# A change to a kernel

A Trainium2 kernel in raw Bass. Each change is traced through the code before it is run; then its result is given, and at the end why.

## The inputs

From the reference program:

~~~python
kernel_name = 'mk_vit_tower_cls_d1_tok_img256_r4_7a7680'
~~~

The reference program's inputs, by name, type and shape:

~~~text
x: float32 [8, 64, 64, 64]
cls_tok: float32 [1, 1, 64]
L0_tok_conv1_w: float32 [16, 64]
L0_tok_conv1_b: float32 [16]
L0_tok_bn_gamma: float32 [16]
L0_tok_bn_beta: float32 [16]
L0_tok_bn_mean: float32 [16]
L0_tok_bn_var: float32 [16]
L0_tok_conv2_w: float32 [9, 16]
L0_tok_conv2_b: float32 [9]
L0_attn_W_Q: float32 [64, 64]
L0_attn_W_K: float32 [64, 64]
L0_attn_W_V: float32 [64, 64]
L0_ffn_attention_mask: float32 [8, 1, 1, 1024]
L0_ffn_wr: float32 [64, 1]
L0_ffn_br: float32 [1]
L0_ffn_w1: float32 [64, 256]
L0_ffn_b1: float32 [256]
L0_ffn_w2: float32 [256, 64]
L0_ffn_b2: float32 [64]
~~~

## The kernel

This version passes the check below. Parts that the changes do not touch are left out, as marked.

~~~python
from contextlib import ExitStack
import concourse.bass as bass
import numpy as np
from concourse import mybir
B, C, H, W = 8, 64, 64, 64
NPAIR = B // 2
CR = C // 4
TAPS = 9
SEQ = C * H + 1
D = W
CH = C * H // 128
HID = 4 * D
GAMMA = 0.96875
# ... lines 14 to 16 left out
HS, WS = 5, 16
WB = W // WS
NG = -(-H // HS)
PR, PC = HS + 2, WS + 2
YROW = CR + 1
ROWS_PER_CONV = 512 // W
# ... lines 23 to 36 stand in the diff
    return at
NCONST = _layout()
def small_constants():
    c = np.zeros((128, NCONST), np.float32)
    def put(name, rows, a):
        s, e = CONST[name]
        c[:rows, s:e] = a.reshape(rows, e - s)
# ... lines 44 to 50 left out
        for rw in range(3):
# ... lines 52 to 55 left out
    sel = np.zeros((27, 3, PR * PC))
    for r in range(PR):
        for s in range(PC):
            for h in range(HS):
                for w in range(WS):
                    tm[r * PC + s, h, w] = 0 <= r - h <= 2 and 0 <= s - w <= 2
            for rh in range(3):
                for rw in range(3):
# ... lines 64 to 69 stand in the diff
        for rw in range(3):
            for k in range(CR):
                sp[k, 64 * u + rw * YROW + k] = 1
            one[64 * u + rw * YROW + CR] = 1
# ... lines 74 to 79 left out
def position_tables():
# ... lines 81 to 90 left out
    for trig in (np.cos(ang), np.sin(ang)):
        t = np.stack([trig * q, trig * k], axis=1)
        out.append(t.reshape(CH, 128, 64).transpose(1, 0, 2))
# ... lines 94 to 99 stand in the diff
        def sb(name, shape, dt=fp32):
            return ctx.enter_context(nc.sbuf_tensor(name, shape, dt))
        def sem(name):
            return ctx.enter_context(nc.semaphore(name))
        h_dram = nc.dram_tensor("h_scratch", [B, C * H * W], fp32, kind="Internal").ap()
        cst = sb("cst", [128, NCONST])
        def const(name, rows=128):
            s, e = CONST[name]
            return cst[0:rows, s:e]
        cos_t = sb("cos_t", [128, CH, 64])
        sin_t = sb("sin_t", [128, CH, 64])
        wqkv = sb("wqkv", [128, 3, D])
        wqk_bd = sb("wqk_bd", [128, 2, 2, 2, 32])
# ... lines 113 to 130 stand in the diff
        y_raw = scores
        y3 = sb("y3", [128, H, W])
        patch = sb("patch", [128, 2, WB, 128])
        taps = sb("taps", [128, 2, 2, HS, W])
        strip = sb("strip", [128, 4, HS, W])
        X = sb("X", [128, 2, CH, D])
        xn = sb("xn", [128, CH, 2, D])
        base = sb("base", [128, 2, CH, D])
        yraw = sb("yraw", [128, 2, CH, D])
        xT = sb("xT", [128, CH, 128])
        sq = sb("sq", [128, CH, D])
        st = sb("st", [128, 5, CH])
        terms = sb("terms", [128, 4, 512])
        t1, t2 = terms[:, 0:2, :], terms[:, 2:4, :]
        qk = sb("qk", [128, 2, 512])
        V = sb("V", [128, VRING, 2, 128])
        QKT = sb("QKT", [128, QRING, 2, 2, 128])
# ... lines 148 to 160 stand in the diff
        hi = sb("hi", [128, 2, COLS])
# ... lines 162 to 168 stand in the diff
        wsel = sb("wsel", [128, 2, COLS])
        rank = sb("rank", [128, 2, COLS])
        pa = ctx.enter_context(nc.psum_tensor("pa", [128, 2, 512], fp32))
        pv = ctx.enter_context(nc.psum_tensor("pv", [128, 512], fp32))
# ... lines 173 to 183 stand in the diff
        s_app, s_strd = sem("involution_done"), sem("strip_ready")
        s_sum, s_mean, s_cent, s_sq, s_ss, s_var, s_rstd, s_norm = (sem("ln_" + n) for n in (
            "sum", "mean", "centred", "squared", "square_sum", "variance", "rstd", "normed"))
        s_base = sem("base_ready")
        s_xt, s_xte = sem("tokens_transposed"), sem("xT_ready")
        s_qkv, s_rot, s_qk, s_v = sem("qkv_done"), sem("rotated"), sem("qk_ready"), sem("v_ready")
        s_tr, s_qkt, s_u, s_state = sem("qk_transposed"), sem("qkt_ready"), sem("kv_done"), sem("state_ready")
        s_sc, s_ret, s_o, s_h2 = sem("scores_done"), sem("ret_ready"), sem("retention_done"), sem("h2_ready")
        s_w, s_wt = sem("router_done"), sem("router_read")
        s_cmp, s_cnt, s_chain = sem("count_asked"), sem("count_done"), sem("router_step")
        s_hid, s_gelu, s_y, s_yev = sem("hidden_done"), sem("gelu_done"), sem("ffn_done"), sem("ffn_read")
# ... lines 195 to 199 left out
        def wait(eng, s, j, per_pair, n):
            reg, add = j
            n += add * per_pair
            if isinstance(reg, int):
                if reg * per_pair + n > 0:
                    eng.wait_ge(s, 1 + reg * per_pair + n)
            else:
                eng.wait_ge(s, reg * per_pair + (1 + max(n, 0)))
        def pair(j):
# ... lines 209 to 215 stand in the diff
        def walk(eng, first, retention, involution, ffn):
            first()
            with eng.Fori(0, NPAIR - 1) as i:
# ... lines 219 to 224 left out
        def _(sp):
            loads = [0]
            def load(dst, src):
                loads[0] += 1
                sp.dma_start(dst, src).then_inc(s_load, 16)
# ... lines 230 to 235 left out
            def store_strips(j):
                for g in range(NG):
                    nh = rows(g)
                    wait(sp, s_strd, j, NG, g + 1)
                    dst = h_dram[bass.ds(pair(j) * 2, 2), :].rearrange("b (c n) -> (b c) n", c=C)
                    sp.dma_start(dst[:, g * HS * W:(g * HS + nh) * W],
                                 strip[:, g % 4, 0:nh, :].rearrange("p h w -> p (h w)")).then_inc(s_strip[g % 4], 16)
            def load_tokens(j):
                for n in range(4):
                    per = 16 * len(range(n, NG, 4))
                    wait(sp, s_strip[n], j, per, per)
                wait(sp, s_base, j, 2, 0)
                for u in range(2):
                    src = h_dram[bass.ds(pair(j) * 2 + u, 1), :].rearrange("a (c l d) -> l (a c) d", l=128, d=D)
                    for c0 in range(0, CH, CH // 2):
                        sp.dma_start(X[:, u, c0:c0 + CH // 2, :], src[:, c0:c0 + CH // 2, :]).then_inc(s_xl, 16)
            def store_result(j):
                for u in range(2):
# ... lines 254 to 279 stand in the diff
            assert 16 * loads[0] == N_SETUP_LOADS
            load_image((0, 0), (1,))
            for n, tab in enumerate((cos_t, sin_t)):
                sp.dma_start(tab[:, :, :], tables[n, :, :, :]).then_inc(s_tab, 16)
# ... lines 284 to 296 left out
        def _(pool):
            def y3_masks(j):
                for n in range(NCONV):
                    wait(pool, s_yraw, j, NCONV, n + 1)
                    r0 = n * ROWS_PER_CONV
                    nc.gpsimd.tensor_tensor(
# ... lines 303 to 305 left out
                        ALU.mult).then_inc(s_y3, 1)
            def centre(j, kind, u):
                wait(pool, s_mean, j, 4, 2 * kind + u + 1)
                wait(pool, s_xt, j, 2 * NFILL, NFILL * kind)
# ... lines 310 to 319 stand in the diff
                                        ALU.mult).then_inc(s_norm, 1)
            def layer_norm(j, kind):
                for u in range(2):
                    centre(j, kind, u)
                    normalise(j, kind, u)
# ... lines 325 to 341 stand in the diff
                    wait(pool, s_u, j, NSLOT, t - 1)
                    o, a, b = (v[:, t % 2, :].rearrange("p (f e n) -> p f e n", e=2, n=32) for v in (qk, t1, t2))
                    nc.gpsimd.tensor_tensor(o[:, :, 0, :], a[:, :, 0, :], b[:, :, 0, :], ALU.subtract)
                    nc.gpsimd.tensor_tensor(o[:, :, 1, :], a[:, :, 1, :], b[:, :, 1, :], ALU.add).then_inc(s_qk, 1)
# ... lines 346 to 352 stand in the diff
                    nc.gpsimd.tensor_tensor(base[:, u, :, :], X[:, u, :, :], xn[:, :, u, :],
                                            ALU.add).then_inc(s_base, 1)
# ... lines 355 to 357 left out
            def ffn(j, more):
                if more:
                    layer_norm((j[0], j[1] + 1), 0)
                for u in range(2):
                    wait(pool, s_yev, j, NQ, NQ)
# ... lines 363 to 367 left out
        def _(act):
# ... lines 369 to 413 left out
            def retention(j):
                read_transposes(j, 0)
                for k in range(NSLOT + 1):
                    if not isinstance(j[0], int) and k % 8 >= 2 and k % 8 < 2 + WB:
                        cut_image((j[0], j[1] + 1), k // 8, k % 8 - 2)
                    if k < NSLOT:
                        wait(act, s_qkv, j, NSLOT, k + 1)
                        wait(act, s_o, j, NSLOT, k - VRING + 1)
                        nc.scalar.activation(V[:, k % VRING, :, :].rearrange("p c d -> p (c d)"),
                                             pv[:, 0:256], ACT.Copy).then_inc(s_v, 1)
                    if k >= 1:
# ... lines 425 to 427 left out
                        nc.scalar.activation(QKT[:, t % QRING, :, :, :].rearrange("p c a l -> p (c a l)"),
                                             pt[:, :], ACT.Copy).then_inc(s_qkt, 1)
                if isinstance(j[0], int) and j[0] == NPAIR - 1:
                    for u in range(2):
                        square(j, 1, u)
            def ffn(j, more):
# ... lines 434 to 468 stand in the diff
        @block.vector
        def _(dve):
            def ln_mean(j, kind, u):
                n = 2 * kind + u
                if kind == 0:
                    wait(dve, s_xl, j, 64, 64)
                else:
                    wait(dve, s_h2, j, NSLOT, NSLOT)
                wait(dve, s_cent, j, 4, n)
                nc.vector.tensor_reduce(st[:, 0, :], X[:, u, :, :], AX.X, ALU.add).then_inc(s_sum, 1)
                wait(dve, s_sum, j, 4, n + 1)
                nc.vector.tensor_scalar(st[:, 1, :], st[:, 0, :], 1.0 / D, None, ALU.mult).then_inc(s_mean, 1)
            def ln_var(j, kind, u):
                n = 2 * kind + u
                wait(dve, s_sq, j, 4, n + 1)
                nc.vector.tensor_reduce(st[:, 2, :], sq[:, :, :], AX.X, ALU.add).then_inc(s_ss, 1)
# ... lines 485 to 494 stand in the diff
                wait(dve, s_gen, j, 2 * NG, 2 * g + u + 1)
                wait(dve, s_app, j, NG, g - 1)
                shape = [K, nh, WB, WS]
                nc.vector.tensor_tensor(
# ... lines 499 to 501 left out
                    ALU.mult).then_inc(s_taps, 1)
            def involution(j):
                for g in range(NG):
                    for u in range(2):
# ... lines 506 to 540 stand in the diff
                after(n + 1)
                nc.vector.tensor_scalar(cst1[:, 1:2], cst1[:, 0:1], 1.0 / D, None, ALU.mult).then_inc(s_setup, 1)
                after(n + 2)
                nc.vector.tensor_scalar(dst, src, cst1[:, 1:2], None, ALU.subtract).then_inc(s_setup, 1)
                after(n + 3)
                nc.vector.scalar_tensor_tensor(ctmp, dst, 1.0, dst, ALU.mult, ALU.mult,
                                               accum_out=cst1[:, 0:1]).then_inc(s_setup, 1)
                after(n + 4)
# ... lines 549 to 581 stand in the diff
                wait(dve, s_qkv, j, NSLOT, t + 1)
                wait(dve, s_qk, j, NSLOT, t - 1)
                ch = slice(2 * t, 2 * t + 2)
# ... lines 585 to 595 left out
            def states(j, t):
                wait(dve, s_u, j, NSLOT, t + 1)
                wait(dve, s_o, j, NSLOT, t - 3)
                for c in range(2):
                    ch = 2 * t + c
                    wait(dve, s_state, j, CH + 1, ch + 1)
                    for u in range(2):
                        r = slice(64 * u, 64 * u + 64)
                        last = nc.vector.scalar_tensor_tensor(P[r, ch % PRING, u, :], P[r, (ch - 1) % PRING, u, :],
# ... lines 605 to 644 left out
            def ffn(j, more):
                n = [0]
                def link(ins):
                    n[0] += 1
                    ins.then_inc(s_chain, 1)
                    wait(dve, s_chain, j, NCHAIN, n[0])
                asked = [0]
# ... lines 652 to 658 stand in the diff
                    return pt[:, 2 * (asked[0] % 2):2 * (asked[0] % 2) + 2]
                def search(vals):
# ... lines 661 to 680 left out
                valid = const("valid").rearrange("p (u c) -> p u c", u=2)
# ... lines 682 to 684 left out
                bc = cand[:, :].unsqueeze(2).broadcast_to([128, 2, COLS])
# ... lines 686 to 688 left out
                link(nc.vector.scalar_tensor_tensor(lo[:, :, :], cmp2[:, :, :], 70000.0, lo[:, :, :], ALU.mult, ALU.add))
                link(nc.vector.memset(cand[:, :], 32769.0))
                search(lo)
# ... lines 692 to 698 stand in the diff
                for u in range(2):
                    link(nc.vector.tensor_tensor_scan(rank[:, u, :], const("ones")[:, 0:COLS],
                                                      totals[:, u * COLS:(u + 1) * COLS], 0.0, ALU.mult, ALU.add))
                flat = rank[:, :, :].rearrange("p u c -> p (u c)")
                link(nc.vector.tensor_tensor(flat, flat, totals, ALU.subtract))
# ... lines 704 to 710 stand in the diff
                cz = czz.rearrange("p (u d) -> p u d", u=2)
                link(nc.vector.tensor_tensor(cz, cy.unsqueeze(1).broadcast_to([1, 2, D]),
                                             wsel[0:1, :, 0:1].broadcast_to([1, 2, D]), ALU.mult))
                nc.vector.tensor_tensor(cz, cz, cbase.unsqueeze(1).broadcast_to([1, 2, D]), ALU.add).then_inc(s_cls, 1)
                for u in range(2):
                    wait(dve, s_yb, j, 2, u + 1)
                    nc.vector.tensor_tensor(yraw[:, u, :, :], yraw[:, u, :, :],
                                            wsel[:, u, 1:COLS].unsqueeze(2).broadcast_to([128, CH, D]),
                                            ALU.mult).then_inc(s_mul, 1)
# ... lines 720 to 726 left out
        def _(pe):
            mm = nc.tensor.matmul
            def involution(j):
# ... lines 730 to 739 left out
                for k in range(NG + 1):
                    if k < NG:
                        g, nh = k, rows(k)
                        K = (nh + 2) * PC
                        wait(pe, s_patch, j, NG, g - 1)
                        for b in range(WB):
                            last = nc.tensor.transpose(p_patch[g % 2][0:K, 128 * b:128 * b + 128],
                                                       xblk[:, b, HS * g:HS * g + nh + 2, :].rearrange("p r s -> p (r s)"),
                                                       const("ident"))
                        last.then_inc(s_pt, 1)
# ... lines 750 to 760 stand in the diff
                        K = (nh + 2) * PC
                        wait(pe, s_patch, j, NG, g + 1)
                        wait(pe, s_taps, j, 2 * NG, 2 * g + 2)
                        wait(pe, s_strd, j, NG, g - 1)
                        for b in range(WB):
                            for u in range(2):
                                dst = ps[64 * u:64 * u + 64, 2 + g % 2, 0:nh * W].rearrange("p (h w) -> p h w", w=W)
                                last = mm(dst[:, :, WS * b:WS * b + WS], patch[0:K, g % 2, b, 64 * u:64 * u + 64],
                                          taps[0:K, g % 2, u, 0:nh, WS * b:WS * b + WS], start=True, stop=True)
                        last.then_inc(s_app, 1)
            def transposes(j, kind):
                for u in range(2):
                    wait(pe, s_norm, j, 4, 2 * kind + u + 1)
                for n in range(NFILL):
                    if n >= 2:
                        wait(pe, s_xte, j, 2 * NFILL, NFILL * kind + n - 1)
                    for c in range(4):
                        last = nc.tensor.transpose(pa[:, n % 2, 128 * c:128 * c + 128], xn[:, 4 * n + c, :, :].rearrange("p u d -> p (u d)"),
# ... lines 779 to 785 stand in the diff
                wait(pe, s_taps, j, 2 * NG, 2 * NG)
                wait(pe, s_patch, j, NG, NG)
                wait(pe, s_yraw, j, NCONV, NCONV)
                transposes(j, 0)
                wait(pe, s_xte, j, 2 * NFILL, NFILL)
                for k in range(NSLOT + 3):
                    if k < NSLOT:
# ... lines 793 to 795 left out
                        for c in range(2):
# ... lines 797 to 799 left out
                            last = mm(pv[:, 128 * c:128 * c + 128], lhsT,
# ... lines 801 to 830 left out
                    if 0 <= k - 3 < NSLOT:
# ... lines 832 to 835 left out
                        for c in range(2):
# ... lines 837 to 839 left out
                            for u in range(2):
                                last = mm(ps[:, 2, 128 * c + 64 * u:128 * c + 64 * u + 64], RT[:, t % 2, u, c, :],
                                          V[:, t % VRING, c, 64 * u:64 * u + 64], start=False, stop=(u == 1))
                        last.then_inc(s_o, 1)
            def ffn(j, more):
# ... lines 845 to 847 left out
                if more:
# ... lines 849 to 851 left out
                    wait(pe, s_yraw, nx, NCONV, NCONV)
                    wait(pe, s_patch, nx, NG, NG)
                transposes(j, 1)
                wait(pe, s_xte, j, 2 * NFILL, 2 * NFILL)
                for ch in range(CH):
                    last = mm(pv[:, 2 * ch:2 * ch + 2], xT[:, ch, :], wr_bd[:, :], start=True, stop=True)
                last.then_inc(s_w, 1)
                def count(n):
# ... lines 860 to 925 stand in the diff
        'L0_ffn_wr', 'L0_ffn_br', 'L0_ffn_w1', 'L0_ffn_b1', 'L0_ffn_w2', 'L0_ffn_b2']
def kernel(**inputs):
# ... lines 928 to 942 left out
~~~

## The check

Each version is built for the chip and then run in the instruction-level simulator with its race detector on. The run must end, and the outputs must be finite and agree with the reference within bounds. A version can fail by a data race, a semaphore race, a deadlock, NaN or inf, wrong values, a read of memory that it has not written, or a refusal by the build. The simulator fills memory that was never written with NaN and refuses most reads of bytes that still belong to an earlier tile.

## Change 1, to the kernel above

~~~diff
--- before.py
+++ after.py
@@ -23,14 +23,16 @@
 NCONV = H // ROWS_PER_CONV
 NSLOT = CH // 2
 NFILL = CH // 4
-NQ = CH // 4 * 2
+NQ = CH // 2
+NB = HID // 64
 COLS = CH + 1
 VRING, QRING, PRING = 4, 3, 8
 CONST = {}
 def _layout():
     at = 0
     for name, n in (("ident", 128), ("cmask", 128), ("tri", 128), ("ones", 128), ("ymask", 64),
-                    ("tmask", HS * WS), ("sel", 3 * PR * PC), ("spread", 128), ("valid", 2 * COLS),
+                    ("tmask", HS * WS), ("sel", 3 * PR * PC), ("blocks", 128),
+                    ("rep", 27), ("spread", 128), ("valid", 2 * COLS),
                     ("onerow", 1)):
         CONST[name] = (at, at + n)
         at += n
@@ -64,6 +66,12 @@
                     sel[rw * TAPS + (r - rh) % 3 * 3 + (s - rw) % 3, rh, r * PC + s] = 1
     put("tmask", PR * PC, tm)
     put("sel", 27, sel)
+    bl = np.zeros((27, 128))
+    for rw in range(3):
+        for u in range(2):
+            bl[rw * TAPS:(rw + 1) * TAPS, 64 * u + rw * YROW:64 * u + (rw + 1) * YROW] = 1
+    put("blocks", 27, bl)
+    put("rep", TAPS, np.tile(np.eye(TAPS), 3))
     sp = np.zeros((CR, 128))
     one = np.zeros((128, 1))
     for u in range(2):
@@ -94,6 +102,7 @@
     return np.ascontiguousarray(np.stack(out), dtype=np.float32)
 def vit_tower(nc, x, cls_tok, conv1_w, conv1_b, bn_gamma, bn_beta, bn_mean, bn_var, conv2_w, conv2_b,
               W_Q, W_K, W_V, wr, br, w1, b1, w2, b2, consts, tables, out):
+    bf16 = mybir.dt.bfloat16
     fp32, i32, u32 = mybir.dt.float32, mybir.dt.int32, mybir.dt.uint32
     ALU, ACT, AX = mybir.AluOpType, mybir.ActivationFunctionType, mybir.AxisListType
     with ExitStack() as ctx:
@@ -113,18 +122,22 @@
         wv_bd = sb("wv_bd", [128, 2, D])
         wrt = sb("wrt", [128, 1])
         wr_bd = sb("wr_bd", [128, 2])
-        w1t = sb("w1t", [128, HID])
-        w2t = sb("w2t", [128, 2, D])
-        b1t = sb("b1t", [128, 2])
+        w1_bd = sb("w1_bd", [128, NB, 2, 64])
+        w2_bd = sb("w2_bd", [128, NB, 2, D])
+        b1t = sb("b1t", [128, NB])
         b2t = sb("b2t", [128, D])
         brt = sb("brt", [128, 1])
         bn5 = sb("bn5", [CR, 5])
         c1w = sb("c1w", [CR, C])
+        c2t = sb("c2t", [TAPS, YROW])
+        c2rep = sb("c2rep", [TAPS, 128])
         c2bd = sb("c2bd", [27, 128])
         bnp = sb("bnp", [128, 5])
         bns = sb("bns", [128, 4])
         w1_conv = sb("w1_conv", [128, 128])
-        gen_w = sb("gen_w", [128, 3, PR * PC])
+        gen_w = sb("gen_w", [128, 2, 3, PR * PC])
+        ones_b = sb("ones_b", [128, 128], bf16)
+        tri_b = sb("tri_b", [128, 128], bf16)
         half = sb("half", [128, CH])
         xblk = sb("xblk", [128, WB, H + 2, PC])
         scores = sb("scores", [128, 2, 512])
@@ -148,13 +161,13 @@
         RT = scores[:, :, :].rearrange("p r (u c n) -> p r u c n", u=2, c=2)
         P = sb("P", [128, PRING, 2, D])
         P0 = sb("P0", [128, D])
-        hid = terms[:, :, :].rearrange("p (k m) n -> p k m n", m=2)
+        hid = terms[:, :, :].rearrange("p (k m) (b n) -> p k (m b) n", m=2, b=2)
         cl = sb("cl", [1, 832])
         crow, cxn, ctmp, cqkv, ck, ch2, cxn2, cy, cbase, czz = (cl[:, a:b] for a, b in (
             (0, 64), (64, 128), (128, 192), (192, 384), (384, 448), (448, 512), (512, 576), (576, 640),
             (640, 704), (704, 832)))
         cst1 = sb("cst1", [1, 8])
-        ccol = sb("ccol", [128, 4])
+        ccol = sb("ccol", [128, 2 + NB])
         w_cls = sb("w_cls", [1, 1])
         wt = sb("wt", [128, 2, COLS])
         key = sb("key", [128, 2, 2, COLS], i32)
@@ -162,7 +175,8 @@
         lo = sb("lo", [128, 2, COLS])
         cmp = sb("cmp", [128, 2, COLS])
         cmp2 = sb("cmp2", [128, 2, COLS])
-        part = sb("part", [128, 2])
+        tie = sb("tie", [128, 2, COLS], bf16)
+        part = sb("part", [128, 2], bf16)
         cand = sb("cand", [128, 2])
         dlt = sb("dlt", [128, 2])
         need = sb("need", [128, 2])
@@ -173,11 +187,11 @@
         pt = ctx.enter_context(nc.psum_tensor("pt", [128, 512], fp32))
         ps = ctx.enter_context(nc.psum_tensor("ps", [128, 4, 512], fp32))
         p_patch = (pv, pt)
-        s_load, s_tab, s_x, s_xl, s_out = sem("weights_loaded"), sem("tables_loaded"), sem("image_loaded"), sem("tokens_loaded"), sem("stored")
+        s_load, s_cload, s_tab, s_x, s_xl, s_out = sem("weights_loaded"), sem("conv_weights_loaded"), sem("tables_loaded"), sem("image_loaded"), sem("tokens_loaded"), sem("stored")
         s_strip = [sem(f"strip_stored{n}") for n in range(4)]
         s_setup = sem("setup_step")
         s_pad, s_blk = sem("image_padding_zero"), sem("image_cut")
-        s_memz = sem("weights_zeroed")
+        s_memz, s_zero = sem("weights_zeroed"), sem("tiles_zeroed")
         s_conv, s_yraw, s_y3 = sem("conv1_done"), sem("relu_done"), sem("y3_ready")
         s_pt, s_patch = sem("patch_transposed"), sem("patch_ready")
         s_gen, s_taps = sem("taps_made"), sem("taps_masked")
@@ -209,7 +223,8 @@
             return j[0] + j[1]
         def rows(g):
             return min(HS, H - HS * g)
-        N_SETUP_LOADS = 16 * 34
+        N_SETUP_LOADS = 16 * 17
+        N_CONV_LOADS = 16 * 9
         NREQ = 2 * 16 + 2
         NCHAIN = 119
         block = ctx.enter_context(nc.Block())
@@ -254,26 +269,17 @@
                     wait(sp, s_fin, j, 2, u + 1)
                     dst = out[bass.ds(pair(j) * 2 + u, 1), 1:SEQ, :].rearrange("a (c l) d -> l (a c) d", l=128)
                     sp.dma_start(dst, yraw[:, u, :, :]).then_inc(s_out, 16)
-            load(cst[:, :], consts)
             load_image((0, 0), (0,))
-            for n, a in enumerate((conv1_b, bn_mean, bn_gamma, bn_beta, bn_var)):
-                load(bn5[:, n:n + 1], a.rearrange("(p a) -> p a", a=1))
-            load(c1w[:, :], conv1_w)
-            sp.wait_ge(s_memz, 1)
-            for u in range(2):
-                for rw in range(3):
-                    r, c0 = slice(rw * TAPS, (rw + 1) * TAPS), 64 * u + rw * YROW
-                    load(c2bd[r, c0:c0 + CR], conv2_w)
-                    load(c2bd[r, c0 + CR:c0 + YROW], conv2_b.rearrange("(p a) -> p a", a=1))
+            sp.wait_ge(s_memz, 4)
             for u in range(2):
                 hs = slice(64 * u, 64 * u + 64)
                 for n, a in enumerate((W_Q, W_K, W_V)):
                     load(wqkv[hs, n, :], a)
                 load(wrt[hs, :], wr)
-                load(w1t[hs, :], w1)
-            load(w2t[:, :, :], w2.rearrange("(m p) d -> p m d", m=2))
-            with nc.allow_non_contiguous_dma("256 biases, once"):
-                load(b1t[:, :], b1.rearrange("(m p) -> p m", m=2))
+                load(w1_bd[hs, :, u, :], w1.rearrange("d (b h) -> d b h", h=64))
+                load(w2_bd[hs, :, u, :], w2.rearrange("(b h) d -> h b d", h=64))
+                with nc.allow_non_contiguous_dma("256 biases, once"):
+                    load(b1t[hs, :], b1.rearrange("(b h) -> h b", h=64))
             load(b2t[:, :], b2.partition_broadcast(128))
             load(brt[:, :], br.partition_broadcast(128))
             load(crow, cls_tok[0, :, :])
@@ -310,10 +316,12 @@
                 nc.gpsimd.tensor_tensor(xn[:, :, u, :], X[:, u, :, :],
                                         st[:, 1, :].unsqueeze(2).broadcast_to([128, CH, D]),
                                         ALU.subtract).then_inc(s_cent, 1)
+            def root(j, kind, u):
+                wait(pool, s_var, j, 4, 2 * kind + u + 1)
+                nc.gpsimd.tensor_tensor(st[:, 4, :], st[:, 3, :], half[:, :], ALU.pow).then_inc(s_rstd, 1)
             def normalise(j, kind, u):
                 n = 2 * kind + u + 1
-                wait(pool, s_var, j, 4, n)
-                nc.gpsimd.tensor_tensor(st[:, 4, :], st[:, 3, :], half[:, :], ALU.pow).then_inc(s_rstd, 1)
+                root(j, kind, u)
                 wait(pool, s_rstd, j, 4, n)
                 nc.gpsimd.tensor_tensor(xn[:, :, u, :], xn[:, :, u, :],
                                         st[:, 4, :].unsqueeze(2).broadcast_to([128, CH, D]),
@@ -325,17 +333,20 @@
             for s in counting:
                 pool.sem_inc(s, 1)
             nc.gpsimd.memset(xblk[:, :, :, :], 0.0).then_inc(s_pad, 1)
-            nc.gpsimd.memset(c2bd[:, :], 0.0).then_inc(s_memz, 1)
+            nc.gpsimd.memset(w1_bd[:, :, :, :], 0.0).then_inc(s_memz, 1)
+            nc.gpsimd.memset(w2_bd[:, :, :, :], 0.0).then_inc(s_memz, 1)
             nc.gpsimd.memset(half[:, :], -0.5).then_inc(s_memz, 1)
-            pool.wait_ge(s_memz, 2)
-            pool.wait_ge(s_setup, 2)
+            nc.gpsimd.memset(c2rep[:, :], 0.0).then_inc(s_memz, 1)
+            pool.wait_ge(s_memz, 4)
+            pool.wait_ge(s_setup, 5)
             nc.gpsimd.tensor_tensor(bns[:, 1:2], bns[:, 0:1], half[:, 0:1], ALU.pow).then_inc(s_setup, 1)
-            for n in (13, 27):
-                pool.wait_ge(s_setup, n)
-                nc.gpsimd.tensor_tensor(cst1[:, 3:4], cst1[:, 2:3], half[0:1, 0:1], ALU.pow).then_inc(s_setup, 1)
             def first():
                 y3_masks((0, 0))
-                layer_norm((0, 0), 0)
+                for n in (16, 30):
+                    pool.wait_ge(s_setup, n)
+                    nc.gpsimd.tensor_tensor(cst1[:, 3:4], cst1[:, 2:3], half[0:1, 0:1], ALU.pow).then_inc(s_setup, 1)
+                for u in range(2):
+                    root((0, 0), 0, u)
             def retention(j):
                 for t in range(NSLOT):
                     wait(pool, s_rot, j, NSLOT, t + 1)
@@ -346,7 +357,11 @@
                 if isinstance(j[0], int) and j[0] == NPAIR - 1:
                     norm2(j)
             def norm2(j):
-                layer_norm(j, 1)
+                if isinstance(j[0], int):
+                    for u in range(2):
+                        root(j, 1, u)
+                else:
+                    layer_norm(j, 1)
                 for u in range(2):
                     wait(pool, s_norm, j, 4, 2 + u + 1)
                     wait(pool, s_fin, j, 2, 0)
@@ -434,35 +449,41 @@
                 read_transposes(j, 1)
                 for k in range(NQ + 1):
                     if k < NQ:
-                        for m in range(2):
-                            wait(act, s_hid, j, 2 * NQ, 2 * k + m + 1)
+                        for m in range(NB):
+                            wait(act, s_hid, j, NB * NQ, NB * k + m + 1)
                             wait(act, s_y, j, NQ, k - 1)
-                            nc.scalar.activation(hid[:, k % 2, m, :], ps[:, 2 * (k % 2) + m, :],
+                            nc.scalar.activation(hid[:, k % 2, m, :],
+                                                 ps[:, 2 * (k % 2) + m // 2, 256 * (m % 2):256 * (m % 2) + 256],
                                                  ACT.Gelu_apprx_tanh, bias=b1t[:, m:m + 1]).then_inc(s_gelu, 1)
                     if k >= 1:
                         q = k - 1
-                        cg, u = q // 2, q % 2
                         wait(act, s_y, j, NQ, q + 1)
                         wait(act, s_out, j, 64, 0)
-                        nc.scalar.activation(yraw[:, u, 4 * cg:4 * cg + 4, :].rearrange("p c d -> p (c d)"),
-                                             pa[:, q % 2, 0:256], ACT.Copy).then_inc(s_yev, 1)
+                        nc.scalar.activation(yraw[:, :, 2 * q:2 * q + 2, :],
+                                             pa[:, q % 2, 0:256].rearrange("p (c u d) -> p u c d", c=2, u=2),
+                                             ACT.Copy).then_inc(s_yev, 1)
                     if more and k in (10, 13):
                         square((j[0], j[1] + 1), 0, 0 if k == 10 else 1)
                 wait(act, s_cls, j, 1, 1)
                 for u in range(2):
                     act.dma_start(out[bass.ds(pair(j) * 2 + u, 1), 0, :], czz[:, D * u:D * u + D]).then_inc(s_out, 16)
+            act.dma_start(cst[:, :], consts).then_inc(s_cload, 16)
+            for n, a in enumerate((conv1_b, bn_mean, bn_gamma, bn_beta, bn_var)):
+                act.dma_start(bn5[:, n:n + 1], a.rearrange("(p a) -> p a", a=1)).then_inc(s_cload, 16)
+            act.dma_start(c1w[:, :], conv1_w).then_inc(s_cload, 16)
+            act.dma_start(c2t[:, 0:CR], conv2_w).then_inc(s_cload, 16)
+            act.dma_start(c2t[:, CR:YROW], conv2_b.rearrange("(p a) -> p a", a=1)).then_inc(s_cload, 16)
             act.wait_ge(s_pad, 1)
             for n in range(2):
                 for b in range(WB):
                     cut_image((0, 0), n, b)
-            act.wait_ge(s_load, N_SETUP_LOADS)
-            act.wait_ge(s_setup, 32)
-            for m in range(2):
-                last = nc.scalar.activation(ccol[:, 2 + m:3 + m], pa[:, 0, 4 + m:5 + m],
-                                            ACT.Gelu_apprx_tanh, bias=b1t[:, m:m + 1])
-            last.then_inc(s_setup, 1)
             def first():
                 involution((0, 0), norm2=False)
+                act.wait_ge(s_setup, 35)
+                for m in range(NB):
+                    last = nc.scalar.activation(ccol[:, 2 + m:3 + m], pa[:, 0, 4 + m:5 + m],
+                                                ACT.Gelu_apprx_tanh, bias=b1t[:, m:m + 1])
+                last.then_inc(s_setup, 1)
                 for u in range(2):
                     square((0, 0), 0, u)
             walk(act, first, retention, involution, ffn)
@@ -485,10 +506,23 @@
                 wait(dve, s_ss, j, 4, n + 1)
                 wait(dve, s_rstd, j, 4, n)
                 nc.vector.tensor_scalar(st[:, 3, :], st[:, 2, :], 1.0 / D, EPS, ALU.mult, ALU.add).then_inc(s_var, 1)
+            def centre(j, kind, u):
+                wait(dve, s_mean, j, 4, 2 * kind + u + 1)
+                wait(dve, s_xt, j, 2 * NFILL, NFILL * kind)
+                nc.vector.tensor_tensor(xn[:, :, u, :], X[:, u, :, :],
+                                        st[:, 1, :].unsqueeze(2).broadcast_to([128, CH, D]),
+                                        ALU.subtract).then_inc(s_cent, 1)
+            def normalise(j, kind, u):
+                wait(dve, s_rstd, j, 4, 2 * kind + u + 1)
+                nc.vector.tensor_tensor(xn[:, :, u, :], xn[:, :, u, :],
+                                        st[:, 4, :].unsqueeze(2).broadcast_to([128, CH, D]),
+                                        ALU.mult).then_inc(s_norm, 1)
             def layer_norm(j, kind):
                 for u in range(2):
                     ln_mean(j, kind, u)
+                    centre(j, kind, u)
                     ln_var(j, kind, u)
+                    normalise(j, kind, u)
             def mask_taps(j, g, u):
                 nh = rows(g)
                 K = (nh + 2) * PC
@@ -506,35 +540,46 @@
                         mask_taps(j, g, u)
             def after(n):
                 dve.wait_ge(s_setup, n)
-            dve.wait_ge(s_load, N_SETUP_LOADS)
-            dve.wait_ge(s_memz, 2)
-            nc.vector.memset(w1_conv[:, :], 0.0).then_inc(s_memz, 1)
-            nc.vector.memset(wqk_bd[:, :, :, :, :], 0.0).then_inc(s_memz, 1)
-            nc.vector.memset(wv_bd[:, :, :], 0.0).then_inc(s_memz, 1)
-            nc.vector.memset(wr_bd[:, :], 0.0).then_inc(s_memz, 1)
-            nc.vector.memset(wt[:, :, :], 0.0).then_inc(s_memz, 1)
-            nc.vector.memset(P[:, :, :, :], 0.0).then_inc(s_memz, 1)
-            dve.wait_ge(s_memz, 8)
-            after(1)
+            zeroed = (w1_conv[:, :], wqk_bd[:, :, :, :, :], wv_bd[:, :, :], wr_bd[:, :], wt[:, :, :],
+                      P[:, :, :, :], gen_w[:, :, :, :], ccol[:, :])
+            for a in zeroed:
+                last = nc.vector.memset(a, 0.0)
+            last.then_inc(s_zero, 1)
+            dve.wait_ge(s_zero, 1)
+            dve.wait_ge(s_cload, N_CONV_LOADS)
+            dve.wait_ge(s_memz, 4)
+            nc.vector.tensor_copy(c2rep[:, :].rearrange("p (u n) -> p u n", u=2)[:, :, 0:3 * YROW]
+                                  .rearrange("p u (r k) -> p u r k", k=YROW),
+                                  c2t[:, :].unsqueeze(1).unsqueeze(1).broadcast_to([TAPS, 2, 3, YROW]))
+            nc.vector.tensor_copy(ones_b[:, :], const("ones"))
+            nc.vector.tensor_copy(tri_b[:, :], const("tri")).then_inc(s_setup, 1)
+            after(2)
+            nc.vector.tensor_tensor(c2bd[:, :], pa[0:27, 0, 0:128], const("blocks", 27), ALU.mult).then_inc(s_setup, 1)
+            after(4)
             nc.vector.tensor_copy(bnp[:, :], pa[:, 0, 0:5])
             nc.vector.tensor_scalar(bns[:, 0:1], pa[:, 0, 4:5], EPS, None, ALU.add)
             for u in range(2):
                 hs = slice(64 * u, 64 * u + 64)
                 nc.vector.tensor_copy(w1_conv[hs, 64 * u:64 * u + 64], pa[hs, 1, 64 * u:64 * u + 64])
-                for a in range(2):
-                    nc.vector.tensor_copy(wqk_bd[hs, a, u, :, :],
-                                          wqkv[hs, a, :].rearrange("p (j e) -> p e j", e=2))
-                nc.vector.tensor_copy(wv_bd[hs, u, :], wqkv[hs, 2, :])
-                nc.vector.tensor_copy(wr_bd[hs, u:u + 1], wrt[hs, :])
-            nc.vector.tensor_copy(gen_w[:, :, :].rearrange("p r n -> p (r n)"), pv[:, 0:3 * PR * PC]).then_inc(s_setup, 1)
+                last = nc.vector.tensor_copy(gen_w[hs, u, :, :].rearrange("p r n -> p (r n)"), pv[hs, 0:3 * PR * PC])
+            last.then_inc(s_setup, 1)
             chain = [(bns[:, 2:3], bnp[:, 2:3], bns[:, 1:2], ALU.mult),
                      (bns[:, 0:1], bnp[:, 0:1], bnp[:, 1:2], ALU.subtract),
                      (bns[:, 0:1], bns[:, 0:1], bns[:, 2:3], ALU.mult),
                      (bns[:, 0:1], bns[:, 0:1], bnp[:, 3:4], ALU.add),
                      (bns[:, 3:4], bns[:, 0:1], const("onerow"), ALU.add)]
             for n, (o, a, b, op) in enumerate(chain):
-                after(3 + n)
+                after(6 + n)
                 nc.vector.tensor_tensor(o, a, b, op).then_inc(s_setup, 1)
+            def block_diagonals():
+                for u in range(2):
+                    hs = slice(64 * u, 64 * u + 64)
+                    for a in range(2):
+                        nc.vector.tensor_copy(wqk_bd[hs, a, u, :, :],
+                                              wqkv[hs, a, :].rearrange("p (j e) -> p e j", e=2))
+                    nc.vector.tensor_copy(wv_bd[hs, u, :], wqkv[hs, 2, :])
+                    last = nc.vector.tensor_copy(wr_bd[hs, u:u + 1], wrt[hs, :])
+                last.then_inc(s_zero, 1)
             def cls_norm(n, src, dst):
                 after(n)
                 nc.vector.tensor_reduce(cst1[:, 0:1], src, AX.X, ALU.add).then_inc(s_setup, 1)
@@ -549,33 +594,37 @@
                 nc.vector.tensor_scalar(cst1[:, 2:3], cst1[:, 0:1], 1.0 / D, EPS, ALU.mult, ALU.add).then_inc(s_setup, 1)
                 after(n + 6)
                 nc.vector.tensor_scalar(dst, dst, cst1[:, 3:4], None, ALU.mult).then_inc(s_setup, 1)
-            cls_norm(8, crow, cxn)
-            after(16)
-            nc.vector.tensor_copy(ccol[0:64, 0:1], pa[0:64, 0, 0:1]).then_inc(s_setup, 1)
-            after(18)
-            nc.vector.tensor_copy(cqkv, pa[0:1, 0, 0:192])
-            nc.vector.tensor_copy(ck.rearrange("p (e j) -> p e j", e=2),
-                                  pa[0:1, 0, 64:128].rearrange("p (j e) -> p e j", e=2)).then_inc(s_setup, 1)
-            after(19)
-            nc.vector.scalar_tensor_tensor(ctmp, cqkv[:, 0:64], 1.0, cqkv[:, 64:128], ALU.mult, ALU.mult,
-                                           accum_out=cst1[:, 4:5]).then_inc(s_setup, 1)
-            after(21)
-            nc.vector.tensor_scalar(P0[:, :], pa[:, 1, 0:64], GAMMA ** -128.0, None, ALU.mult)
-            nc.vector.scalar_tensor_tensor(ch2, cqkv[:, 128:192], cst1[:, 4:5], crow,
-                                           ALU.mult, ALU.add).then_inc(s_setup, 1)
-            cls_norm(22, ch2, cxn2)
-            after(30)
-            nc.vector.tensor_copy(ccol[0:64, 1:2], pa[0:64, 0, 0:1])
-            nc.vector.tensor_tensor(cbase, ch2, cxn2, ALU.add).then_inc(s_setup, 1)
-            after(34)
-            nc.vector.tensor_tensor(cy, pa[0:1, 0, 64:128], b2t[0:1, :], ALU.add)
-            nc.vector.tensor_tensor(w_cls[:, :], pa[0:1, 1, 64:65], brt[0:1, :], ALU.add).then_inc(s_setup, 1)
-            after(35)
-            nc.vector.tensor_copy(wt[0:1, :, 0:1].rearrange("p u c -> p (u c)"),
-                                  w_cls[:, :].broadcast_to([1, 2])).then_inc(s_setup, 1)
-            after(36)
+            def class_token():
+                cls_norm(11, crow, cxn)
+                after(19)
+                nc.vector.tensor_copy(ccol[0:64, 0:1], pa[0:64, 0, 0:1]).then_inc(s_setup, 1)
+                after(21)
+                nc.vector.tensor_copy(cqkv, pa[0:1, 0, 0:192])
+                nc.vector.tensor_copy(ck.rearrange("p (e j) -> p e j", e=2),
+                                      pa[0:1, 0, 64:128].rearrange("p (j e) -> p e j", e=2)).then_inc(s_setup, 1)
+                after(22)
+                nc.vector.scalar_tensor_tensor(ctmp, cqkv[:, 0:64], 1.0, cqkv[:, 64:128], ALU.mult, ALU.mult,
+                                               accum_out=cst1[:, 4:5]).then_inc(s_setup, 1)
+                after(24)
+                nc.vector.tensor_scalar(P0[:, :], pa[:, 1, 0:64], GAMMA ** -128.0, None, ALU.mult)
+                nc.vector.scalar_tensor_tensor(ch2, cqkv[:, 128:192], cst1[:, 4:5], crow,
+                                               ALU.mult, ALU.add).then_inc(s_setup, 1)
+                cls_norm(25, ch2, cxn2)
+                after(33)
+                nc.vector.tensor_copy(ccol[0:64, 1:2], pa[0:64, 0, 0:1])
+                nc.vector.tensor_tensor(cbase, ch2, cxn2, ALU.add).then_inc(s_setup, 1)
+                after(37)
+                nc.vector.tensor_tensor(cy, pa[0:1, 0, 64:128], b2t[0:1, :], ALU.add)
+                nc.vector.tensor_tensor(w_cls[:, :], pa[0:1, 1, 64:65], brt[0:1, :], ALU.add).then_inc(s_setup, 1)
+                after(38)
+                nc.vector.tensor_copy(wt[0:1, :, 0:1].rearrange("p u c -> p (u c)"),
+                                      w_cls[:, :].broadcast_to([1, 2])).then_inc(s_setup, 1)
+                after(39)
             def first():
                 involution((0, 0))
+                dve.wait_ge(s_load, N_SETUP_LOADS)
+                block_diagonals()
+                class_token()
                 layer_norm((0, 0), 0)
             def rotate(j, t):
                 ring = t % 2
@@ -652,7 +701,8 @@
                 def total(op, vals, thr, dst):
                     link(nc.vector.tensor_tensor(dst[:, :, :], vals[:, :, :],
                                                  thr[:, :].unsqueeze(2).broadcast_to([128, 2, COLS]), op))
-                    nc.vector.tensor_reduce(part[:, :], dst[:, :, :], AX.X, ALU.add).then_inc(s_cmp, 1)
+                    with nc.allow_low_precision("counts up to COLS are exact in bfloat16"):
+                        nc.vector.tensor_reduce(part[:, :], dst[:, :, :], AX.X, ALU.add).then_inc(s_cmp, 1)
                     asked[0] += 1
                 def counted():
                     wait(dve, s_cnt, j, NREQ, asked[0])
@@ -692,7 +742,7 @@
                 total(ALU.is_gt, lo, cand, cmp)
                 got = counted()
                 link(nc.vector.tensor_scalar(need[:, :], got, -1.0, float(TOPK), ALU.mult, ALU.add))
-                nc.vector.tensor_tensor(cmp2[:, :, :], lo[:, :, :], bc, ALU.is_equal).then_inc(s_cmp, 1)
+                nc.vector.tensor_tensor(tie[:, :, :], lo[:, :, :], bc, ALU.is_equal).then_inc(s_cmp, 1)
                 asked[0] += 1
                 wait(dve, s_cnt, j, NREQ, asked[0])
                 inside, totals = pt[:, 64:64 + 2 * COLS], pt[:, 192:192 + 2 * COLS]
@@ -704,7 +754,7 @@
                 link(nc.vector.tensor_tensor(flat, flat, inside, ALU.add))
                 link(nc.vector.tensor_tensor(rank[:, :, :], rank[:, :, :],
                                              need[:, :].unsqueeze(2).broadcast_to([128, 2, COLS]), ALU.is_lt))
-                link(nc.vector.tensor_tensor(rank[:, :, :], rank[:, :, :], cmp2[:, :, :], ALU.mult))
+                link(nc.vector.tensor_tensor(rank[:, :, :], rank[:, :, :], tie[:, :, :], ALU.mult))
                 link(nc.vector.tensor_tensor(rank[:, :, :], rank[:, :, :], cmp[:, :, :], ALU.add))
                 wait(dve, s_out, j, 64, 0)
                 link(nc.vector.tensor_tensor(wsel[:, :, :], rank[:, :, :], wt[:, :, :], ALU.mult))
@@ -750,11 +800,10 @@
                         wait(pe, s_y3, j, NCONV, (HS * g + nh - 1) // ROWS_PER_CONV + 1)
                         for u in range(2):
                             wait(pe, s_taps, j, 2 * NG, 2 * (g - 1) + u + 1)
-                            r = slice(64 * u, 64 * u + 3 * YROW)
                             dst = ps[0:K, u, 0:nh * W].rearrange("p (h w) -> p h w", w=W)
                             for rh in range(3):
-                                last = mm(dst[:, rh:nh:3, :], gen_w[r, rh, 0:K],
-                                          y3[r, HS * g + rh:HS * g + nh:3, :], start=True, stop=True)
+                                last = mm(dst[:, rh:nh:3, :], gen_w[:, u, rh, 0:K],
+                                          y3[:, HS * g + rh:HS * g + nh:3, :], start=True, stop=True)
                             last.then_inc(s_gen, 1)
                     if k >= 1:
                         g, nh = k - 1, rows(k - 1)
@@ -779,7 +828,7 @@
                                                    const("ident"))
                     last.then_inc(s_xt, 1)
             def retention(j):
-                wait(pe, s_gelu, j, 2 * NQ, 0)
+                wait(pe, s_gelu, j, NB * NQ, 0)
                 wait(pe, s_yev, j, NQ, 0)
                 wait(pe, s_cls, j, 1, 0)
                 wait(pe, s_strd, j, NG, NG)
@@ -860,66 +909,77 @@
                     wait(pe, s_cmp, j, NREQ, n + 1)
                     if n < NREQ - 1:
                         c0 = 2 * ((n + 1) % 2)
-                        mm(pt[:, c0:c0 + 2], const("ones"), part[:, :], start=True, stop=True).then_inc(s_cnt, 1)
+                        mm(pt[:, c0:c0 + 2], ones_b[:, :], part[:, :], start=True, stop=True).then_inc(s_cnt, 1)
                     else:
-                        tie = cmp2[:, :, :].rearrange("p u c -> p (u c)")
-                        mm(pt[:, 64:64 + 2 * COLS], const("tri"), tie, start=True, stop=True)
-                        mm(pt[:, 192:192 + 2 * COLS], const("ones"), tie, start=True, stop=True).then_inc(s_cnt, 1)
+                        ties = tie[:, :, :].rearrange("p u c -> p (u c)")
+                        mm(pt[:, 64:64 + 2 * COLS], tri_b[:, :], ties, start=True, stop=True)
+                        mm(pt[:, 192:192 + 2 * COLS], ones_b[:, :], ties, start=True, stop=True).then_inc(s_cnt, 1)
                 for k in range(NQ + 1):
                     if k < NQ:
-                        cg, u = k // 2, k % 2
-                        r = slice(64 * u, 64 * u + 64)
-                        for m in range(2):
-                            wait(pe, s_gelu, j, 2 * NQ, 2 * (k - 2) + m + 1)
-                            mm(ps[:, 2 * (k % 2) + m, :], w1t[r, 128 * m:128 * m + 128],
-                               xT[r, 4 * cg:4 * cg + 4, :].rearrange("p c l -> p (c l)"),
+                        for m in range(NB):
+                            wait(pe, s_gelu, j, NB * NQ, NB * (k - 2) + (m | 1) + 1)
+                            mm(ps[:, 2 * (k % 2) + m // 2, 256 * (m % 2):256 * (m % 2) + 256],
+                               w1_bd[:, m, :, :].rearrange("p u h -> p (u h)"),
+                               xT[:, 2 * k:2 * k + 2, :].rearrange("p c l -> p (c l)"),
                                start=True, stop=True).then_inc(s_hid, 1)
-                            count(2 * k + m)
+                            if m % 2:
+                                count(2 * k + m // 2)
                     if k >= 1:
                         q = k - 1
-                        wait(pe, s_gelu, j, 2 * NQ, 2 * q + 2)
+                        wait(pe, s_gelu, j, NB * NQ, NB * q + NB)
                         wait(pe, s_yev, j, NQ, q - 1)
-                        for c in range(4):
-                            for m in range(2):
-                                last = mm(pa[:, q % 2, 64 * c:64 * c + 64], hid[:, q % 2, m, 128 * c:128 * c + 128],
-                                          w2t[:, m, :], start=(m == 0), stop=(m == 1))
+                        for c in range(2):
+                            for m in range(NB):
+                                last = mm(pa[:, q % 2, 128 * c:128 * c + 128], hid[:, q % 2, m, 128 * c:128 * c + 128],
+                                          w2_bd[:, m, :, :].rearrange("p u d -> p (u d)"),
+                                          start=(m == 0), stop=(m == NB - 1))
                         last.then_inc(s_y, 1)
                 for n in range(2 * NQ, NREQ):
                     count(n)
-            pe.wait_ge(s_load, N_SETUP_LOADS)
+            pe.wait_ge(s_cload, N_CONV_LOADS)
+            pe.wait_ge(s_setup, 1)
+            mm(pa[0:27, 0, 0:128], const("rep", TAPS), c2rep[:, :], start=True, stop=True).then_inc(s_setup, 1)
+            pe.wait_ge(s_setup, 3)
             mm(pa[:, 0, 0:5], const("spread", CR), bn5[:, :], start=True, stop=True)
             for u in range(2):
                 mm(pa[64 * u:64 * u + 64, 1, 64 * u:64 * u + 64], c1w[:, :], const("spread", CR)[:, 0:64],
                    start=True, stop=True)
+            n = PR * PC
             for rh in range(3):
-                n = PR * PC
                 last = mm(pv[:, n * rh:n * rh + n], c2bd[:, :], const("sel", 27)[:, n * rh:n * rh + n],
                           start=True, stop=True)
             last.then_inc(s_setup, 1)
-            pe.wait_ge(s_setup, 15)
-            nc.tensor.transpose(pa[0:64, 0, 0:1], cxn, const("ident", 1)[:, 0:1]).then_inc(s_setup, 1)
-            pe.wait_ge(s_setup, 17)
-            mm(pa[0:1, 0, 0:192], ccol[0:64, 0:1], wqkv[0:64, :, :].rearrange("p a d -> p (a d)"),
-               start=True, stop=True).then_inc(s_setup, 1)
-            pe.wait_ge(s_setup, 20)
-            for u in range(2):
-                last = mm(pa[64 * u:64 * u + 64, 1, 0:64], ck, cqkv[:, 128:192], start=True, stop=True)
-            last.then_inc(s_setup, 1)
-            pe.wait_ge(s_setup, 29)
-            nc.tensor.transpose(pa[0:64, 0, 0:1], cxn2, const("ident", 1)[:, 0:1]).then_inc(s_setup, 1)
-            pe.wait_ge(s_setup, 31)
-            for m in range(2):
-                mm(pa[:, 0, 4 + m:5 + m], w1t[0:64, 128 * m:128 * m + 128], ccol[0:64, 1:2], start=True, stop=True)
-            mm(pa[0:1, 1, 64:65], ccol[0:64, 1:2], wrt[0:64, :], start=True, stop=True).then_inc(s_setup, 1)
-            pe.wait_ge(s_setup, 33)
-            for m in range(2):
-                last = mm(pa[0:1, 0, 64:128], ccol[:, 2 + m:3 + m], w2t[:, m, :], start=(m == 0), stop=(m == 1))
-            last.then_inc(s_setup, 1)
-            pe.wait_ge(s_setup, 36)
-            pe.wait_ge(s_memz, 8)
-            pe.wait_ge(s_tab, 32)
+            pe.wait_ge(s_setup, 11)
+            def class_token():
+                wait(pe, s_yraw, (0, 0), NCONV, NCONV)
+                pe.wait_ge(s_load, N_SETUP_LOADS)
+                pe.wait_ge(s_setup, 18)
+                nc.tensor.transpose(pa[0:64, 0, 0:1], cxn, const("ident", 1)[:, 0:1]).then_inc(s_setup, 1)
+                pe.wait_ge(s_setup, 20)
+                mm(pa[0:1, 0, 0:192], ccol[0:64, 0:1], wqkv[0:64, :, :].rearrange("p a d -> p (a d)"),
+                   start=True, stop=True).then_inc(s_setup, 1)
+                pe.wait_ge(s_setup, 23)
+                for u in range(2):
+                    last = mm(pa[64 * u:64 * u + 64, 1, 0:64], ck, cqkv[:, 128:192], start=True, stop=True)
+                last.then_inc(s_setup, 1)
+                pe.wait_ge(s_setup, 32)
+                nc.tensor.transpose(pa[0:64, 0, 0:1], cxn2, const("ident", 1)[:, 0:1]).then_inc(s_setup, 1)
+                pe.wait_ge(s_setup, 34)
+                for m in range(NB):
+                    mm(pa[:, 0, 4 + m:5 + m], w1_bd[:, m, :, :].rearrange("p u h -> p (u h)"), ccol[:, 1:2],
+                       start=True, stop=True)
+                mm(pa[0:1, 1, 64:65], ccol[0:64, 1:2], wrt[0:64, :], start=True, stop=True).then_inc(s_setup, 1)
+                pe.wait_ge(s_setup, 36)
+                for m in range(NB):
+                    last = mm(pa[0:1, 0, 64:128], ccol[0:64, 2 + m:3 + m], w2_bd[0:64, m, 0, :],
+                              start=(m == 0), stop=(m == NB - 1))
+                last.then_inc(s_setup, 1)
+                pe.wait_ge(s_setup, 39)
+                pe.wait_ge(s_zero, 2)
+                pe.wait_ge(s_tab, 32)
             def first():
                 involution((0, 0))
+                class_token()
             walk(pe, first, retention, involution, ffn)
 _INS = ['x', 'cls_tok', 'L0_tok_conv1_w', 'L0_tok_conv1_b', 'L0_tok_bn_gamma', 'L0_tok_bn_beta', 'L0_tok_bn_mean',
         'L0_tok_bn_var', 'L0_tok_conv2_w', 'L0_tok_conv2_b', 'L0_attn_W_Q', 'L0_attn_W_K', 'L0_attn_W_V',
~~~

### Trace

1. The hunks in order:
 - Constants: NQ = 16, NB = 4; consts `blocks` and `rep`.
 - Tiles: `w1_bd`, `w2_bd`, `c2t`, `c2rep`, a split `gen_w`, bf16 `ones_b`, `tri_b`, `tie`, `part`; `hid` becomes four 256-column blocks.
 - Semaphores: `s_cload`, `s_zero`; load counts 17 and 9.
 - SP: weight loads. Pool: `root`, four memsets, setup waits 5, 16, 30.
 - ACT: FFN blocks, conv loads, late class-token gelu.
 - DVE: `centre`/`normalise`, renumbered setup chain, late `class_token`.
 - Router: bf16 counts.
 - PE: full-height gen matmuls, four-block FFN in `ps`, `pa`, late `class_token`.

2. Load counts. SP per u: three of `wqkv`, then `wrt`, `w1_bd`, `w2_bd`, `b1t`, which is 7; twice gives 14, plus `b2t`, `brt`, `crow` is 17. ACT: `cst` 1, `bn5` 5, `c1w` 1, `c2t` 2, which is 9. Both match. The weight loads follow `sp.wait_ge(s_memz, 4)`, and Pool alone increments `s_memz`, four times. The zero fill cannot land on top of weights.

3. Setup chain. DVE 1, PE 2, DVE 3 (`c2bd`), PE 4, DVE 5 (`gen_w`), Pool 6, five chain operations 7 to 11. `cls_norm(11)` gives 12 to 16, Pool 17, DVE 18; PE 19, DVE 20, PE 21, DVE 22 and 23, PE 24, DVE 25. `cls_norm(25)` gives 26 to 30, Pool 31, DVE 32; PE 33, DVE 34, PE 35, ACT 36, PE 37, DVE 38 and 39. Every wait names the value just before its own increment.

4. Can the later placement deadlock? DVE enters `class_token` after `involution`; Pool meets waits 16 and 30 after `y3_masks`; PE after `involution`; ACT waits 35 after its own involution. None of those involutions needs a class-token value in a printed line. No cycle appears.

5. Conv weights. `rep` is [9, 27], so the product in `pa[0:27, 0, 0:128]` repeats `c2rep` three times, and `blocks` keeps the matching rw. Columns 51 to 63 of each half are zero from the memset. `gen_w[hs, u]` is copied and the other half is zero from `zeroed`. The gen matmul now reads all 128 partitions of `y3`; the extra rows meet zero weights. The operands of the `y3` write are left out, but `w1_conv`, `bnp` and `bns` are filled over all partitions, so the printed lines show no NaN source.

6. Class token FFN. `ccol[:, 1:2]` has rows 64 to 127 zeroed by DVE; `w1_bd[:, m]` gives block m in rows 0 to 63, and only `ccol[0:64, 2 + m]` is used with `w2_bd[0:64, m, 0, :]`. The values hold. ACT reads `pa` bank 0 only after value 35, and PE rewrites it only after 36.

7. DVE layer norm. Does Pool overwrite `st[:, 4, :]` before DVE has read it? Pool's `root` for u = 1 waits `s_var` 2, which DVE raises behind `normalise` for u = 0 in its strict FIFO. `xn` is rewritten after ACT's square through `s_sq`, `s_ss`, `s_var`, `s_rstd`. Other callers of DVE's `layer_norm` lie in left-out lines; nothing printed shows a double centre.

8. Space in bytes per partition. `cst` 5536; tables 16384; weights and setup tiles to `half` about 12268; `xblk` 19008; `scores` 4096; `y3` 16384; patch, taps, strip 14336; X, xn, base, yraw, xT 81920; `sq` and `st` 8832; terms, qk, V, QKT 22528; P and P0 4352; `cl` and small ones about 3388; router tiles about 2536. The sum is about 211568. The usable space is about 208 KiB, and rounding small tiles up adds roughly 500. It fits narrowly.

9. bf16 counts. `part` holds sums of at most 33, exact in bf16, and the reduce sits under `allow_low_precision`. `ones_b`, `tri_b` and `tie` are 0 or 1 and both matmul operands are bf16. `tie` is written before `s_cmp`. Legal and exact.

10. FFN, PE side. Per k: `mm(ps[:, 2 * (k % 2) + m // 2, 256 * (m % 2):256 * (m % 2) + 256], ...)`, each `.then_inc(s_hid, 1)`. For k = 0: m = 0 writes bank 0 columns 0:256, m = 1 writes bank 0 columns 256:512, m = 2 and 3 do the same in bank 1. In fp32, 512 columns fill one 2 KiB bank, so two blocks share each bank, over all four quadrants. Before, m = 0 and m = 1 had whole separate banks.

11. The PE wait is `NB * (k - 2) + (m | 1) + 1`. At k = 2, m = 0 it asks for both gelus of bank 0 from k = 0, so an old read of the bank is finished before a new write. At k = 15 it names round 13 in the same way. That direction is closed.

12. Is the other direction closed? ACT waits `wait(act, s_hid, j, NB * NQ, NB * k + m + 1)`. For k = 0, m = 0 that is one block past the pair's base, met when the first matmul ends. ACT then reads `ps[:, 0, 0:256]`. PE's next matmul, m = 1, writes `ps[:, 0, 256:512]`, and its wait names only k − 2; between them stands no `count`, since `if m % 2` puts it after odd m. ACT reads bank 0 and PE writes bank 0 with no ordering.

13. Does anything else hold ACT back? `wait(act, s_y, j, NQ, k - 1)` concerns round k − 2. In a middle round k = 8 the pair is the same: gelu 8,0 needs `s_hid` 33 past base, while matmul 8,1 needs the gelus of round 6. The same holds for m = 2 and 3 in bank 1, and at k = 15 in banks 2 and 3. The columns are disjoint, so data would be right byte-wise, but the Trainium skill's PSUM page says a TensorE write and a ScalarE read in the same bank and quadrant collide even at disjoint columns, and that guarding must be by bank. The m = 1 matmul directly follows m = 0 on PE, so overlap is the ordinary schedule.

14. FFN second product: `pa[:, q % 2, 128c...]` is read by ACT only after `s_y` for the whole q, and rewritten after `s_yev` of q − 2. `hid` is guarded by `s_gelu` up to NB*q+NB and `s_y`. The u and c order in the `yraw` view agrees with the block-diagonal output.

15. Weighing: setup, counts, values and space hold as printed. The `ps` bank shared by two blocks with a one-block ACT wait is unordered in every FFN round. The forecast is a PSUM bank conflict between PE's odd-block write and ACT's even-block gelu read.

Verdict before the run: it fails with a data race (chance of passing: 14 in 100).

### Result

The version failed with a data race.

~~~text
PsumBankConflict: PSUM bank conflict (core 0): Activation READ(ps) and the earlier PE WRITE(ps) both use PSUM bank 4, partitions 0-31, and nothing orders them: the earlier instruction is PE instruction #955 and engine Activation is only synchronized with PE instructions through #954.
Prior Instruction I-5642 :  PE Matmult wait:S[gelu_done]>=R[PE_tmp_4405] out=[dt.float32@ps_set+256:[[2048, 128], [1, 256]]] in=[dt.float32@xT_set:[[4096, 128], [1, 256]], dt.float32@w1_bd_set+128:[[512, 128], [1, 128]]] start_tensor_calc=True stop_tensor_calc=True tile_size=(128, 128) tile_position=(0, 0)  update:S[hidden_done]++1
Current Instruction I-1172 : ACT Activation wait:S[ffn_done]>=R[Activation_tmp_827] out=[dt.float32@terms_set:[[2048, 128], [1, 256]]] in=[dt.float32@ps_set:[[2048, 128], [1, 256]], dt.float32@b1t_set:[[4, 128], [1, 1]], 1, 0] func=ActivationFunctionType.Gelu_apprx_tanh  update:S[gelu_done]++1
~~~

## Trying a fix

Step 12 found it. PSUM bank 4 is `ps` bank 0: PE's write at `ps_set+256` is block m = 1, and Activation's read at `ps_set` is the m = 0 gelu, ordered only through PE #954. ACT's wait must cover the bank's pair; step 13 extends this to m = 2.

~~~diff
--- before.py
+++ after.py
@@ -451,5 +451,5 @@
                     if k < NQ:
                         for m in range(NB):
-                            wait(act, s_hid, j, NB * NQ, NB * k + m + 1)
+                            wait(act, s_hid, j, NB * NQ, NB * k + (m | 1) + 1)
                             wait(act, s_y, j, NQ, k - 1)
                             nc.scalar.activation(hid[:, k % 2, m, :],
~~~

Even m now waits for the odd matmul, so both writes to a bank precede its first read; PE already waits for both gelus before reuse. The odd matmul needs only gelus of round k - 2, so no cycle arises. No space or semaphore total changes. The remaining risk is a fault hidden until now, likely in DVE layer-norm callers on left-out lines or in later router work. Chance of passing: 77 in 100.

The patched version passed the check.

The run confirms that the one-line patch clears the reported conflict, and no fault hidden behind it showed; the patched version was not run on a chip. It cures the fault, because ACT now waits for both matmuls that write the bank. It gives up only the overlap of an even block's gelu with the odd block's matmul, which was the fault itself. The same line mends m = 2, and no other printed place needs mending.

## Why change 1 failed

The deciding rule comes from the message and the Trainium skill's PSUM page: TensorE and ScalarE may not use one bank and quadrant at once, even at disjoint columns. By that page a chip would be harmed: overlap raises `PSUM_COLLISION` and colliding reads mostly return wrong data (not run). Before the change each m had a whole bank, so `2 * k + m + 1` sufficed.

The trace in hindsight. The forecast of the trace was right. Step 12 decided it, with step 10 giving the shared bank and step 13 the page's rule.

Step 3 is false in "Every wait names the value just before its own increment": `pe.wait_ge(s_setup, 11)` and the waits for 39 have no `s_setup` increment of their own behind them. The numbering itself recounts correctly, and so does the 211568 bytes of step 8.

Step 5 partly rested on left-out operands of the `y3` write, step 7 on left-out callers and squares, and step 4 on printed lines only. The patched version differs in one ACT wait, so under the checker the setup chain, space, bf16 counts and late class token raise nothing.

To carry over. When a change packs two matmul outputs into one PSUM bank and the same quadrants, check every pair of a TensorE write and another engine's access there, even at disjoint columns: one of the two must be ordered after the other. Either the read waits for the write, as in this patch, or the write waits for the read.
